# A change to a kernel

A Trainium2 kernel in raw Bass. Each change is traced through the code before it is run; then its result is given, and at the end why.

## The inputs

The reference program's inputs, by name, type and shape:

~~~text
x: float32 [2, 1024, 256]
ctx_1024: float32 [2, 77, 256]
L0_xattn_w_q: float32 [256, 256]
L0_xattn_w_k: float32 [256, 256]
L0_xattn_w_v: float32 [256, 256]
L0_xattn_w_o: float32 [256, 256]
L0_ffn_gate_w: float32 [8, 256]
L0_ffn_w1: float32 [8, 256, 256]
L0_ffn_w2: float32 [8, 256, 256]
L0_ffn_w3: float32 [8, 256, 256]
L0_ffn_sw1: float32 [256, 256]
L0_ffn_sw2: float32 [256, 256]
L0_ffn_sw3: float32 [256, 256]
L0_ffn_expert_bias: float32 [8]
~~~

## The kernel

This version passes the check below. Parts that the changes do not touch are left out, as marked.

~~~python
import numpy as np
import concourse.bass as bass
from concourse import mybir
F32 = mybir.dt.float32
F32R = mybir.dt.float32r
BF16 = mybir.dt.bfloat16
I32 = mybir.dt.int32
U32 = mybir.dt.uint32
ALU = mybir.AluOpType
ACT = mybir.ActivationFunctionType
AXX = mybir.AxisListType.X
P = 128
BATCH, SEQ, DIM = 2, 1024, 256
KEYS, HEADS = 77, 16
HD = DIM // HEADS
TOKENS = BATCH * SEQ
TILES = TOKENS // P
TILES_PER_BATCH = SEQ // P
KT = DIM // P
EXPERTS, TOPK = 8, 2
EPS = 1e-5
BANK = 512
HEADS_PER_BANK = 4
BANK_COLS = HEADS_PER_BANK * KEYS
HALF_COLS = HEADS * KEYS // 2
# ... lines 26 to 36 stand in the diff
SPLIT_BESIDE = {2: 6, 3: 7, 4: 8, 13: 9, 17: 10, 21: 11, 25: 12, 48: 13, 49: 14, 50: 15}
HOME = (2, 3, 0, 1, 4, 5, 2, 3, 4, 5, 2, 3, 4, 5, 2, 3)
UP = 2 * DIM
EW = KT * UP + KT * DIM
# ... lines 41 to 47 left out
PART = 512
PARTS = (EXPERTS + 1) * EW // PART
PART_ORDER = tuple(range(EXPERTS * EW // PART, PARTS)) + tuple(range(EXPERTS * EW // PART))
SHARED_PARTS = EW // PART
STAGES = 4
PIECE = 256
GROUPS = ((0, 4), (4, 4), (8, 2), (10, 2), (12, 2), (14, 2))
# ... lines 55 to 59 left out
SUM_GROUPS = ((0, 2), (2, 2), (4, 2), (6, 2), (8, 1), (9, 2), (11, 2), (13, 2), (15, 1))
LOGIT_COL, COUNT_COL = DIM, DIM + 32
RANK_COL, PEAK_COL = DIM, DIM
# ... lines 63 to 70 stand in the diff
            return g
    return None
CHOICE, MASKS, PLACES = 4, 5, 6
def group_of(t):
    return max(g for g, (first, _) in enumerate(GROUPS) if first <= t)
# ... lines 76 to 83 left out
def need(eng, semaphore, value):
    if value > 0:
        eng.wait_ge(semaphore, value)
def live(t):
    return 0 <= t < TILES
def parts_at(i):
    if not 0 <= i - SPLIT_FROM < len(SPLIT_PARTS):
        return []
    done = sum(SPLIT_PARTS[:i - SPLIT_FROM])
    return list(range(done, done + SPLIT_PARTS[i - SPLIT_FROM]))
def cols(n, width=DIM):
    return bass.ds(n * width, width)
def v3(t, a):
    return t.rearrange("p (a b) -> p a b", a=a)
def layer_kernel(nc, x, xt, ctxt, wqt, wkt, wvt, wot, gatet, bias, wffn, out):
    def sb(name, n, dt=F32):
        return nc.alloc_sbuf_tensor(name, [P, n], dt)
# ... lines 101 to 103 left out
    value_rows = nc.dram_tensor("value_rows", [BATCH, HEADS * KEYS, HD], F32, kind="Internal").ap()
    x_t = x2_t = sb("x_t", TILES * DIM)
    rows = sb("rows", ROW_BUFS * ROW)
    wk, wv = rows[:, 0:KT * DIM], rows[:, KT * DIM:2 * KT * DIM]
    early = 2 * KT * DIM
    ctx_t = rows[:, early:early + KT * BATCH * KEYS]
    early += KT * BATCH * KEYS
    k_raw_hi = rows[:, early:early + 2 * BATCH * KEYS].bitcast(F32R)
    early += 2 * BATCH * KEYS
    k_raw_lo = rows[:, early:early + 2 * BATCH * KEYS].bitcast(F32R)
# ... lines 114 to 121 stand in the diff
    w_hi = sb("w_hi", (EXPERTS + 1) * EW, F32R)
# ... lines 123 to 129 stand in the diff
    val_mask = sb("val_mask", VN)
    upper = sb("upper", P, BF16)
    ones = sb("ones", P, BF16)
# ... lines 133 to 139 left out
    stats1, mv1, rstd1 = sb("stats1", 6), sb("mv1", 2 * TILES), sb("rstd1", TILES)
    ve1, ve2 = sb("ve1", TILES), sb("ve2", TILES)
    minus_half = sb("minus_half", 1)
# ... lines 143 to 153 stand in the diff
    chosen, ranks2, dest_f = (sb(n, 4 * TOPK) for n in ("chosen", "ranks2", "dest_f"))
    mask = sb("mask", TILES * EXPERTS, BF16)
    mask_sum = sb("mask_sum", (len(GROUPS) + 1) * EXPERTS, BF16)
# ... lines 157 to 163 left out
    homes = [[v[:, a:a + DIM] for v in pair] for pair, a in (
        ((x2_hi, x2_lo), 0), ((x2_hi, x2_lo), DIM), ((k_hi, k_lo), 0), ((k_hi, k_lo), DIM),
        ((k_hi, k_lo), 2 * BANK_COLS), ((k_hi, k_lo), 2 * BANK_COLS + DIM))]
    shared_hi, shared_lo = ([homes[home][half] for home in HOME] for half in range(2))
    act_s, hid = sb("act_s", DIM), sb("hid", 2 * DIM)
    h_hi, h_lo = sb("h_hi", DIM, F32R), sb("h_lo", DIM, F32R)
    v_raw = hid[0:KEYS, 0:BATCH * DIM]
    v_rows = v_rows0[:, :], act_s[:, 0:CHUNKS * HD]
    is_mine, shares = sb("is_mine", TOPK), sb("shares", TOPK)
    share, place = sb("share", TILES_B), sb("place", TILES_B, I32)
    list_rows = probs[:, 0:LIST_BUFS * ROW]
    y_rows = probs_t[:, 0:2 * DIM]
    passed = probs_t[:, 2 * DIM:2 * DIM + TILES_B * EXPERTS]
    passed_n = probs_t[:, 2 * DIM + TILES_B * EXPERTS:2 * DIM + 2 * TILES_B * EXPERTS]
    sum_tiles = w_hi[:, 0:TILES * TOPK * DIM].bitcast(F32).rearrange("p (t w) -> p t w", t=TILES)
    psum = nc.alloc_psum_tensor("psum", [P, 8 * BANK], F32)
    bank = [psum[:, n * BANK:(n + 1) * BANK] for n in range(8)]
    o_b, q_b, a_b, r_b = bank[4:8]
    hidden_b, ht_b, y_b = (bank[1], bank[0]), bank[3], bank[2]
    score_view = (psum[:, 0:4 * BANK].rearrange("p (g c) -> p g c", g=4)[:, :, 0:BANK_COLS]
                  .rearrange("p g (h k) -> p g h k", k=KEYS))
    s = {name: nc.alloc_semaphore(name) for name in (
        "x0_in x1_in x2_in x3_in xt0_in xt1_in xt2_in xt3_in ctx_in wk_in wq_in wv_in wo_in gate_in bias_in "
        "w_in0 w_in1 w_in2 w_in3 split_hi split_lo "
# ... lines 188 to 194 stand in the diff
        "b_added b_y b_mine b_share b_meta b_out0 b_out1 "
        "c_in0 c_in1 c_in2 c_in3 c_in4 c_in5 c_in6 c_in7 c_in8 c_pool c_first c_sum c_out").split()}
    w_in, scat = [s[f"w_in{n}"] for n in range(STAGES)], [s[f"scat{n}"] for n in range(ROW_BUFS)]
    b_in, b_out = [s[f"b_in{n}"] for n in range(LIST_BUFS)], [s["b_out0"], s["b_out1"]]
    c_in = [s[f"c_in{n}"] for n in range(len(SUM_GROUPS))]
    links_of = [2 + 2 * n + 6 for _, n in GROUPS]
    links_before = [sum(links_of[:g]) for g in range(len(GROUPS))]
    with nc.Block() as block:
        @block.sync
        def _(sp):
            x_tiles = x.rearrange("(t p) d -> p t d", p=P)
            resid_tiles = resid[:, :].rearrange("p (t d) -> p t d", d=DIM)
            xt_tiles, turned = xt.rearrange("p (t d) -> p t d", d=DIM), v3(x_t[:, :], TILES)
# ... lines 208 to 214 left out
            for b in range(BATCH):
                to = v3(v_rows[b], CHUNKS)
                sp.dma_start(to[:, 0:WHOLE_CHUNKS, :], value_rows[b, 0:WHOLE_CHUNKS * P, :]
                             .rearrange("(c p) d -> p c d", p=P)).then_inc(s[f"v_in{b}"], 16)
                sp.dma_start(to[0:CHUNK_REST, WHOLE_CHUNKS, :],
# ... lines 220 to 223 left out
            for n, part in enumerate(PART_ORDER):
# ... lines 225 to 227 left out
                need(sp, s["split_lo"], (n - STAGES + 1) * (PART // PIECE))
# ... lines 229 to 240 left out
            for j in range(TILES_B):
                row = sp.value_load(row_i[0:1, j:j + 1], min_val=0, max_val=EXPERTS * REGION)
                need(sp, s["b_t_ps"], j - LIST_BUFS + 1)
                need(sp, s["b_meta"], j - LIST_BUFS + 1)
# ... lines 245 to 250 left out
            for n, (t, tiles) in enumerate(SUM_GROUPS):
                sp.dma_start(sum_tiles[:, t:t + tiles, :], token_tiles[:, t:t + tiles, :]).then_inc(c_in[n], 16)
            out_tiles = out.rearrange("(t p) d -> p t d", p=P)
            for n, (t, tiles) in enumerate(SUM_GROUPS):
# ... lines 255 to 258 left out
        def _(pool):
            fills = ((ident, 0.0), (head_of, 1.0), (mean_of, 1.0 / DIM), (val_mask, 1.0), (upper, 1.0), (ones, 1.0),
                     (silu_table, 0.0), (ones_e, 1.0), (minus_half, -0.5), (row_max, 0.0), (v_rows0, 0.0), (act_s, 0.0))
            for t, value in fills:
                pool.memset(t[:, :], value).then_inc(s["filled"], 1)
            pool.memset(probs[:, HEADS * KEYS:PCOLS], 0.0).then_inc(s["filled"], 1)
# ... lines 265 to 270 left out
            def cut(t, op, fill, base, pattern, per_partition):
                pool.affine_select(out=t, in_=t, compare_op=op, fill=fill, base=base, pattern=[pattern],
                                   channel_multiplier=per_partition).then_inc(s["masked"], 1)
            cut(ident[:, :], ALU.not_equal, 1.0, 0, [-1, P], 1)
            cut(head_of[:, :], ALU.is_ge, 0.0, 0, [-HD, 2 * HEADS_PER_BANK], 1)
            pool.wait_ge(s["masked"], 2)
            cut(head_of[:, :], ALU.is_ge, 0.0, HD - 1, [HD, 2 * HEADS_PER_BANK], -1)
# ... lines 278 to 289 stand in the diff
                need(pool, s["pads_done"], 1 if a else 0)
                pool.memset(pad_rows[:, a:b], value).then_inc(s["pads_done"], 1)
            for a, extra in ((ID_EVEN, 0), (ID_ODD, P)):
# ... lines 293 to 298 left out
            def norm_scale(t):
                pool.wait_ge(s["ln2_step"], 4 * (t + 1))
                pool.tensor_tensor(rstd2[:, t:t + 1], ve2[:, t:t + 1], minus_half[:, :],
                                   ALU.pow).then_inc(s["rstd2_done"], 1)
                pool.wait_ge(s["rstd2_done"], 2 * t + 1)
                pool.tensor_tensor(shift2[:, t:t + 1], minus_mean[:, t:t + 1], rstd2[:, t:t + 1],
                                   ALU.mult).then_inc(s["rstd2_done"], 1)
            def scatter(t):
                slot = t % ROW_BUFS
                pool.wait_ge(s["dest_done"], group_of(t) + 1)
                for k in range(TOPK):
                    n = t * TOPK + k
# ... lines 311 to 316 stand in the diff
                    to = bass.ds(PART_ORDER[n] * PART + piece * PIECE, PIECE)
                    of = bass.ds((n % STAGES) * PART + piece * PIECE, PIECE)
                    pool.tensor_tensor(w_lo[:, to], w_stage[:, of], w_hi[:, to].bitcast(F32),
# ... lines 320 to 325 stand in the diff
                for n in parts[:2]:
                    low_part(n)
                if live(i - 2):
                    norm_scale(i - 2)
                if live(i + 1):
# ... lines 331 to 336 stand in the diff
            scatter(10)
            norm_scale(TILES - 1)
            scatter(11)
# ... lines 340 to 343 left out
            for j in range(TILES_B):
                par = j % 2
                pool.wait_ge(s["b_y"], j + 1)
                pool.indirect_dma_start(
                    results, bass.IndirectOffsetOnAxis(ap=place[:, j:j + 1], axis=0),
                    y_rows[:, cols(par)], None).then_inc(b_out[par], 16)
            for g in range(POOL_SUMS):
# ... lines 351 to 353 left out
                for u in range(tiles):
                    pool.tensor_tensor(x2_t[:, cols(t + u)], rows_b[:, u, 0:DIM], rows_b[:, u, DIM:],
                                       ALU.add).then_inc(s["c_pool"], 1)
# ... lines 357 to 363 stand in the diff
            def copied(to, source, ready, value, done):
                act.wait_ge(s[ready], value)
                act.activation(to, source, ACT.Copy).then_inc(s[done], 1)
            act.wait_ge(s["k_ps"], 1)
            act.activation(k_raw_hi, r_b[:, 0:2 * BATCH * KEYS], ACT.Copy,
                           scale=float(HD) ** -0.5).then_inc(s["k_high"], 1)
            def peaks(i):
                copied(peak_t[:, :], q_b[:, PEAK_COL:PEAK_COL + P], "peak_ps", i + 1, "peak_out")
            def exponentials(i, g):
# ... lines 373 to 378 stand in the diff
            def probs_out(i, g):
                n = min(BANK, PCOLS - BANK * g)
                copied(probs_t[:, BANK * g:BANK * g + n], bank[TURNED_BANK[g]][:, 0:n], "pt_ps", 3 * i + g + 1, "pt_out")
# ... lines 382 to 386 left out
            def tokens_t(t):
                copied(x2_t[:, cols(t)], r_b[:, 0:DIM], "t2_ps", t + 1, "t2_out")
            def logits(t):
                g = group_ending(t)
                if g is not None:
                    act.wait_ge(s["gate_ps"], t + 1)
                    n = GROUPS[g][1] * EXPERTS
                    act.activation(th[:, 0:n], r_b[:, LOGIT_COL:LOGIT_COL + n], ACT.Tanh,
                                   scale=0.5).then_inc(s["tanh_g"], 1)
            def normed_rows(t):
                slot = t % ROW_BUFS
                act.wait_ge(s["rstd2_done"], 2 * t + 2)
                need(act, scat[slot], 16 * TOPK * (t // ROW_BUFS))
                act.activation(rows[:, slot * ROW:slot * ROW + DIM], resid[:, cols(t)], ACT.Identity,
                               scale=rstd2[:, t:t + 1], bias=shift2[:, t:t + 1]).then_inc(s["xn2_done"], 1)
            def shared_high(t):
# ... lines 403 to 406 left out
                elif HOME[t] >= 2:
                    act.wait_ge(s["s_ps"], TILES_PER_BATCH * (HOME[t] // 2))
# ... lines 409 to 422 left out
            def step_b(n):
                copied(h_hi[:, :], ht_b[:, 0:DIM], "b_ht_ps", n + 1, "b_h_high")
# ... lines 425 to 431 left out
                if shared_tile(n) is None:
                    j = n - EARLY
                    act.wait_ge(s["b_y_ps"], n + 1)
                    need(act, b_out[j % 2], (j - j % 2) * 8)
                    act.activation(y_rows[:, cols(j % 2)], y_b[:, 0:DIM], ACT.Copy,
                                   scale=share[:, j:j + 1]).then_inc(s["b_y"], 1)
            copied(q_hi[:, :], q_b[:, 0:DIM], "q_ps", 1, "q_high")
            copied(v_raw, o_b[0:KEYS, 0:BATCH * DIM], "v_ps", 1, "v_out")
            act.wait_ge(s["v_out"], 1)
            act.dma_start(value_rows.rearrange("b (h k) d -> k b h d", k=KEYS),
                          v_raw.rearrange("k (b h d) -> k b h d", b=BATCH, d=HD)).then_inc(s["v_stored"], 16)
            for i in range(TILES):
                if live(i - 3):
                    normed_rows(i - 3)
                if live(i - 4):
# ... lines 447 to 453 left out
                exponentials(i, 1)
                if live(i + 1):
                    copied(q_hi[:, :], q_b[:, 0:DIM], "q_ps", i + 2, "q_high")
# ... lines 457 to 463 stand in the diff
            tokens_t(TILES - 4)
            normed_rows(TILES - 3)
            act.activation(silu_table[:, :], silu_table[:, :], ACT.Silu)
            shared_high(4)
            shared_high(5)
# ... lines 469 to 475 stand in the diff
            copied(h_hi[:, :], ht_b[:, 0:DIM], "b_ht_ps", 1, "b_h_high")
            normed_rows(TILES - 1)
# ... lines 478 to 480 left out
            copied(h_hi[:, :], ht_b[:, 0:DIM], "b_ht_ps", 2, "b_h_high")
# ... lines 482 to 484 left out
        @block.vector
        def _(dve):
# ... lines 487 to 498 stand in the diff
                        tt(v3(part[:, cols(b * 2 + half, BANK_COLS)], HEADS_PER_BANK),
                           raw[:, cols(half * BATCH + b, KEYS)].bitcast(F32).unsqueeze(1)
                           .to_broadcast([P, HEADS_PER_BANK, KEYS]),
                           head_mask[:, :].unsqueeze(2).to_broadcast([P, HEADS_PER_BANK, KEYS]),
                           ALU.mult).then_inc(s["k_masked"], 1)
# ... lines 504 to 511 left out
            def stats_variance(t):
                dve.wait_ge(s["ln1_step"], 3 * t + 2)
                ts(ve1[:, t:t + 1], mv1[:, 2 * t + 1:2 * t + 2], EPS, None, ALU.add).then_inc(s["ln1_step"], 1)
            def residual(t):
                x1 = resid[:, cols(t)]
                dve.wait_ge(s["o_ps"], t + 1)
                tt(x1, x1, a_b[:, 0:DIM], ALU.add).then_inc(s["x1_done"], 1)
                dve.wait_ge(s["x1_done"], t + 1)
                dve.bn_stats(stats2[:, :], x1).then_inc(s["ln2_step"], 1)
            def residual_mean(t):
                dve.wait_ge(s["ln2_step"], 4 * t + 1)
                dve.bn_aggr(mv2[:, 2 * t:2 * t + 2], stats2[:, :]).then_inc(s["ln2_step"], 1)
            def residual_variance(t):
# ... lines 525 to 537 stand in the diff
            def route_choice(g):
                n, done, w = GROUPS[g][1], links_before[g], GROUPS[g][1] * EXPERTS
                step = s["route_step"]
# ... lines 541 to 543 left out
                ts(score[:, 0:w], th[:, 0:w], 0.5, 0.5, ALU.mult, ALU.add).then_inc(step, 1)
                dve.wait_ge(step, done + 1)
                tt(v3(ranked[:, 0:w], n), v3(score[:, 0:w], n),
                   bias_b[:, :].unsqueeze(1).to_broadcast([P, n, EXPERTS]), ALU.add).then_inc(step, 1)
                dve.wait_ge(step, done + 2)
                for u in range(n):
                    dve.max(top8[:, cols(u, EXPERTS)], ranked[:, cols(u, EXPERTS)]).then_inc(step, 1)
                for u in range(n):
                    dve.wait_ge(step, done + 3 + u)
                    dve.max_index(top8_i[:, cols(u, EXPERTS)], top8[:, cols(u, EXPERTS)],
                                  ranked[:, cols(u, EXPERTS)]).then_inc(step, 1)
            def route_masks(g):
                first, n = GROUPS[g]
                slot, done, w = first % ROW_BUFS, links_before[g] + 2 + 2 * n, n * EXPERTS
                meta = rows[:, slot * ROW:(slot + n) * ROW].rearrange("p (t c) -> p t c", t=n)
                hot = onehot[:, 0:2 * w].rearrange("p (t k e) -> p t k e", t=n, k=TOPK)
                step = s["route_step"]
                dve.wait_ge(step, done)
                dve.wait_ge(s["xn2_done"], first + n)
                dve.tensor_copy(v3(chosen[:, 0:n * TOPK], n),
                                v3(top8_i[:, 0:w], n)[:, :, 0:TOPK]).then_inc(step, 1)
                dve.wait_ge(step, done + 1)
                tt(hot, iota_e[:, :].unsqueeze(1).unsqueeze(1).to_broadcast([P, n, TOPK, EXPERTS]),
                   v3(chosen[:, 0:n * TOPK], n).unsqueeze(3).to_broadcast([P, n, TOPK, EXPERTS]),
                   ALU.is_equal).then_inc(step, 1)
                dve.wait_ge(step, done + 2)
                tt(picked[:, 0:2 * w].rearrange("p (t k e) -> p t k e", t=n, k=TOPK), hot,
                   v3(score[:, 0:w], n).unsqueeze(2).to_broadcast([P, n, TOPK, EXPERTS]),
                   ALU.mult).then_inc(step, 1)
                tt(v3(mask[:, first * EXPERTS:first * EXPERTS + w], n), hot[:, :, 0, :], hot[:, :, 1, :],
                   ALU.add).then_inc(step, 1)
                dve.wait_ge(step, done + 4)
                dve.tensor_reduce(meta[:, :, SCORE:SCORE + TOPK],
                                  picked[:, 0:2 * w].rearrange("p (t k e) -> p t k e", t=n, k=TOPK),
                                  axis=AXX, op=ALU.add).then_inc(step, 1)
                with nc.allow_low_precision(reason="counts of at most sixteen are exact in bf16"):
                    dve.tensor_reduce(mask_sum[:, cols(g + 1, EXPERTS)],
                                      mask[:, 0:first * EXPERTS + w].rearrange("p (t e) -> p e t", e=EXPERTS),
                                      axis=AXX, op=ALU.add).then_inc(step, 1)
            def ranks_picked(g):
                first, n = GROUPS[g]
                w = n * EXPERTS
                hot = onehot[:, 0:2 * w].rearrange("p (t k e) -> p t k e", t=n, k=TOPK)
                to = picked_r[:, 0:2 * w].rearrange("p (t k e) -> p t k e", t=n, k=TOPK)
                dve.wait_ge(s["rank_ps"], g + 1)
                tt(to, hot, v3(a_b[:, RANK_COL:RANK_COL + w], n).unsqueeze(2)
                   .to_broadcast([P, n, TOPK, EXPERTS]), ALU.mult).then_inc(s["rank_read"], 1)
            def placed(g):
                first, n = GROUPS[g]
                slot, w = first % ROW_BUFS, n * EXPERTS
                meta = rows[:, slot * ROW:(slot + n) * ROW].rearrange("p (t c) -> p t c", t=n)
                to = picked_r[:, 0:2 * w].rearrange("p (t k e) -> p t k e", t=n, k=TOPK)
                dve.tensor_copy(meta[:, :, EXPERT:EXPERT + TOPK], v3(chosen[:, 0:n * TOPK], n)).then_inc(s["place_step"], 1)
                dve.wait_ge(s["rank_read"], g + 1)
                dve.tensor_reduce(v3(ranks2[:, 0:n * TOPK], n), to, axis=AXX, op=ALU.add).then_inc(s["place_step"], 1)
                dve.tensor_copy(meta[:, :, ID_EVEN:ID_ODD + 1],
                                ids[:, first:first + n].unsqueeze(2).to_broadcast([P, n, 2])).then_inc(s["place_step"], 1)
                dve.wait_ge(s["place_step"], 4 * g + 3)
                stt(dest_f[:, 0:n * TOPK], chosen[:, 0:n * TOPK], float(REGION), ranks2[:, 0:n * TOPK],
                    ALU.mult, ALU.add).then_inc(s["place_step"], 1)
                dve.wait_ge(s["place_step"], 4 * g + 4)
                dve.tensor_copy(dest[:, first * TOPK:(first + n) * TOPK],
                                dest_f[:, 0:n * TOPK]).then_inc(s["dest_done"], 1)
            def shared_low(t):
                dve.wait_ge(s["x2_high"], t + 1)
                tt(shared_lo[t], x2_t[:, cols(t)], shared_hi[t].bitcast(F32),
                   ALU.subtract).then_inc(s["x2_low"], 1)
            dve.wait_ge(s["masked"], 1)
            dve.tensor_reduce(head_row[:, :], ident[:, :].rearrange("p (g j) -> p j g", g=4)[:, 0:HEADS_PER_BANK, :],
                              axis=AXX, op=ALU.add).then_inc(s["head_rows"], 1)
            dve.wait_ge(s["head_rows"], 1)
            ts(v3(of_head[:, :], HEADS_PER_BANK), head_row[:, :].unsqueeze(2)
               .to_broadcast([P, HEADS_PER_BANK, KEYS]), -1.0, None, ALU.mult).then_inc(s["head_rows"], 1)
            dve.wait_ge(s["k_high"], 1)
# ... lines 618 to 624 stand in the diff
            keys(0)
            query_low(0)
            stats_first(0)
            stats_mean(0)
            stats_variance(0)
            for i in range(TILES):
# ... lines 631 to 633 left out
                dve.tensor_reduce(v3(row_max[:, :], 4)[:, :, 0:HEADS_PER_BANK], score_view,
                                  axis=AXX, op=ALU.max).then_inc(s["maxed"], 1)
                if live(i - 2):
                    residual(i - 2)
                    residual_mean(i - 2)
                    residual_variance(i - 2)
# ... lines 640 to 662 stand in the diff
                if g is not None:
                    route_choice(g)
                for t in SHARED_SPLIT.get(i, ()):
                    shared_low(t)
            def x_low(j):
                par = j % 2
                dve.wait_ge(s["b_x_high"], j + 1)
                tt(x2_lo[:, cols(par)], q_b[:, 0:DIM], x2_hi[:, cols(par)].bitcast(F32),
                   ALU.subtract).then_inc(s["b_x_low"], 1)
            def hidden(n):
                par = n % 2
                dve.wait_ge(s["b_silu"], n + 1)
                need(dve, s["b_ht_ps"], n - 1)
                to, up = hid[:, cols(par)], hidden_b[par][:, DIM:2 * DIM]
                if shared_tile(n) is not None:
                    tt(to, act_s[:, :], up, ALU.mult).then_inc(s["b_hid"], 1)
                else:
                    j = n - EARLY
                    stt(to, up, share[:, j:j + 1], act_s[:, :], ALU.mult, ALU.mult).then_inc(s["b_hid"], 1)
            def h_low(n):
                dve.wait_ge(s["b_h_high"], n + 1)
                tt(h_lo[:, :], ht_b[:, 0:DIM], h_hi[:, :].bitcast(F32), ALU.subtract).then_inc(s["b_h_low"], 1)
            def shared_added(n):
                dve.wait_ge(s["b_y_ps"], n + 1)
                acc = resid[:, cols(shared_tile(n))]
                tt(acc, acc, y_b[:, 0:DIM], ALU.add).then_inc(s["b_added"], 1)
# ... lines 689 to 694 left out
            def my_share(j):
                a = (j % LIST_BUFS) * ROW
                dve.wait_ge(s["b_mine"], j + 1)
                tt(shares[:, :], is_mine[:, :], list_rows[:, a + SCORE:a + SCORE + TOPK],
                   ALU.mult).then_inc(s["b_share"], 1)
                a += (ID_EVEN, ID_ODD)[j % 2]
                tt(place[:, j:j + 1], list_rows[:, a:a + 1], is_mine[:, 1:2], ALU.add).then_inc(s["b_share"], 1)
                dve.wait_ge(s["b_share"], 2 * (j + 1))
                tt(share[:, j:j + 1], shares[:, 0:1], shares[:, 1:2], ALU.add).then_inc(s["b_meta"], 1)
# ... lines 704 to 718 left out
                    shared_added(n)
            before, before_last, last = range(len(GROUPS) - 3, len(GROUPS))
            residual(TILES - 2)
# ... lines 722 to 728 stand in the diff
            shared_low(5)
            hidden(0)
            route_choice(before_last)
            residual(TILES - 1)
            residual_mean(TILES - 1)
# ... lines 734 to 740 left out
            route_choice(last)
            shared_added(0)
            h_low(1)
            route_masks(last)
# ... lines 745 to 748 left out
            ranks_picked(last)
            placed(last)
# ... lines 751 to 754 left out
            tt(v3(over[:, :], EXPERTS), counts[:, :].unsqueeze(2).to_broadcast([P, EXPERTS, TILES]),
               iota_m[:, :].unsqueeze(1).to_broadcast([P, EXPERTS, TILES]), ALU.is_gt).then_inc(table, 1)
            step_b(3)
            dve.wait_ge(table, 2)
            dve.tensor_reduce(n_tiles[:, :], v3(over[:, :], EXPERTS), axis=AXX, op=ALU.add).then_inc(table, 1)
            dve.wait_ge(table, 3)
            dve.tensor_tensor_scan(end_tile[:, :], ones_e[:, :], n_tiles[:, :], 0.0,
                                   ALU.mult, ALU.add).then_inc(table, 1)
            dve.wait_ge(table, 4)
            tt(v3(passed, TILES_B), iota_j[:, :].unsqueeze(2).to_broadcast([P, TILES_B, EXPERTS]),
               end_tile[:, :].unsqueeze(1).to_broadcast([P, TILES_B, EXPERTS]), ALU.is_ge).then_inc(table, 1)
            step_b(4)
            dve.wait_ge(table, 5)
            dve.tensor_reduce(expert_f[:, :], v3(passed, TILES_B), axis=AXX, op=ALU.add).then_inc(table, 1)
            tt(v3(passed_n, TILES_B), v3(passed, TILES_B),
               n_tiles[:, :].unsqueeze(1).to_broadcast([P, TILES_B, EXPERTS]), ALU.mult).then_inc(table, 1)
            dve.wait_ge(table, 7)
            dve.tensor_reduce(before_f[:, :], v3(passed_n, TILES_B), axis=AXX, op=ALU.add).then_inc(table, 1)
            dve.wait_ge(table, 8)
            tt(row_f[:, :], iota_j[:, :], before_f[:, :], ALU.subtract).then_inc(table, 1)
            dve.wait_ge(table, 9)
            ts(before_f[:, :], expert_f[:, :], float(REGION), None, ALU.mult).then_inc(table, 1)
            dve.wait_ge(table, 10)
            stt(row_f[:, :], row_f[:, :], float(P), before_f[:, :], ALU.mult, ALU.add).then_inc(table, 1)
            dve.wait_ge(table, 11)
            ts(row_i[:, :], row_f[:, :], float(EXPERTS * REGION), None, ALU.min).then_inc(table, 1)
            ts(column_i[:, :], expert_f[:, :], float(EXPERTS - 1), float(EW), ALU.min, ALU.mult).then_inc(table, 1)
            def summed(g):
                t, tiles = SUM_GROUPS[g]
                acc, rows_b = v3(resid[:, :], TILES)[:, t:t + tiles, :], sum_tiles[:, t:t + tiles, :]
                if g < POOL_SUMS:
                    dve.wait_ge(s["c_pool"], t + tiles)
                    dve.wait_ge(s["b_added"], t + tiles)
                    tt(acc, acc, v3(x2_t[:, :], TILES)[:, t:t + tiles, :], ALU.add).then_inc(s["c_sum"], 1)
# ... lines 789 to 791 left out
                tt(acc, acc, rows_b[:, :, 0:DIM], ALU.add).then_inc(s["c_first"], 1)
                dve.wait_ge(s["c_first"], g - POOL_SUMS + 1)
                tt(acc, acc, rows_b[:, :, DIM:], ALU.add).then_inc(s["c_sum"], 1)
# ... lines 795 to 801 left out
        def _(pe):
            mm = pe.matmul
# ... lines 804 to 808 left out
            def transposed(to, source):
                for kt in range(KT):
                    last = pe.transpose(to[:, cols(kt, P)], source[:, cols(kt, P)], ident[:, :])
                return last
            def values():
                pe.wait_ge(s["wv_in"], 16)
                for b in range(BATCH):
                    for kt in range(KT):
                        last = mm(o_b[0:KEYS, cols(b)], ctx_t[:, cols(kt * BATCH + b, KEYS)], wv[:, cols(kt)],
                                  start=kt == 0, stop=kt == KT - 1)
                last.then_inc(s["v_ps"], 1)
            def queries(t):
# ... lines 821 to 823 left out
                need(pe, s["q_low"], t)
                for half in range(2):
                    for kt in range(KT):
                        last = mm(q_b[:, cols(half, P)], wq_c[:, kt * DIM + half * P:kt * DIM + (half + 1) * P],
                                  x_t[:, t * DIM + kt * P:t * DIM + (kt + 1) * P], start=kt == 0, stop=kt == KT - 1)
                last.then_inc(s["q_ps"], 1)
            def scores(t):
                batch = t // TILES_PER_BATCH
                pe.wait_ge(s["q_low"], t + 1)
                if t % TILES_PER_BATCH == 0:
                    pe.wait_ge(s["k_masked"], 4 * (batch + 1))
                for half in range(2):
                    need(pe, s["pt_out"], 3 * t + half - 1)
                    for r in range(2):
                        band = slice(64 * r, 64 * r + 64)
                        q = [v[band, cols(half, P)] for v in (q_hi, q_lo)]
                        k = [v[band, cols(batch * 2 + half, BANK_COLS)] for v in (k_hi, k_lo)]
                        last = product(bank[2 * r + half][:, 0:BANK_COLS], q, k, group=False)
                last.then_inc(s["s_ps"], 1)
            def peaks(t):
                pe.wait_ge(s["maxed"], t + 1)
                pe.transpose(q_b[:, PEAK_COL:PEAK_COL + P], row_max[:, :], ident[:, :]).then_inc(s["peak_ps"], 1)
            def shifted(t):
# ... lines 847 to 849 left out
                for g in range(4):
                    tile = slice(32 * g, 32 * (g + 1))
                    last = mm(bank[g][:, 0:BANK_COLS], peak_t[tile, :], of_head[tile, :], start=False, stop=True,
                              skip_group_check=True)
                last.then_inc(s["shifted"], 1)
            def probs_transposed(t, lo, hi):
                for c in range(lo, hi):
# ... lines 857 to 882 stand in the diff
                last.then_inc(s["o_ps"], 1)
            def normed_transposed(t):
                pe.wait_ge(s["xn2_done"], t + 1)
                g = group_of(t)
                if GROUPS[g][0] == t:
                    need(pe, s["tanh_g"], g)
                slot = t % ROW_BUFS
                transposed(r_b, rows[:, slot * ROW:slot * ROW + DIM]).then_inc(s["t2_ps"], 1)
            def gates(t):
# ... lines 892 to 894 left out
                a = LOGIT_COL + (t - GROUPS[group_of(t)][0]) * EXPERTS
                for kt in range(KT):
                    last = mm(r_b[:, a:a + EXPERTS], x2_t[:, t * DIM + kt * P:t * DIM + (kt + 1) * P],
                              gate[:, cols(kt, EXPERTS)], start=kt == 0, stop=kt == KT - 1)
                last.then_inc(s["gate_ps"], 1)
            def ranks(g):
                first, n = GROUPS[g]
                pe.wait_ge(s["x1_done"], PROJECTED[g])
                w = n * EXPERTS
                pe.wait_ge(s["route_step"], links_before[g] + links_of[g])
                mm(a_b[:, RANK_COL:RANK_COL + w], upper[:, :], mask[:, first * EXPERTS:first * EXPERTS + w],
                   start=True, stop=False)
                if g:
                    mm(v3(a_b[:, RANK_COL:RANK_COL + w], n), ones[:, :],
                       mask_sum[:, cols(g, EXPERTS)].unsqueeze(1).to_broadcast([P, n, EXPERTS]),
                       start=False, stop=False)
                for u in range(n - 1):
                    left = n - 1 - u
                    last = mm(v3(a_b[:, RANK_COL + (u + 1) * EXPERTS:RANK_COL + w], left), ones[:, :],
                              mask[:, cols(first + u, EXPERTS)].unsqueeze(1).to_broadcast([P, left, EXPERTS]),
                              start=False, stop=u == n - 2)
                last.then_inc(s["rank_ps"], 1)
            def counted():
                mm(r_b[:, COUNT_COL:COUNT_COL + EXPERTS], ones[:, :],
                   mask_sum[:, cols(len(GROUPS), EXPERTS)]).then_inc(s["counts_ps"], 1)
            pe.wait_ge(s["filled"], 3)
            for _ in range(WARM_UP):
                mm(bank[0][:, 0:P], mean_of[:, :], mean_of[:, :])
            pe.wait_ge(s["ctx_in"], 16)
            pe.wait_ge(s["wk_in"], 16)
            for half in range(2):
                for kt in range(KT):
                    last = mm(r_b[:, cols(half, BATCH * KEYS)],
                              wk[:, kt * DIM + half * P:kt * DIM + (half + 1) * P],
                              ctx_t[:, cols(kt, BATCH * KEYS)], start=kt == 0, stop=kt == KT - 1)
            last.then_inc(s["k_ps"], 1)
            pe.wait_ge(s["wq_in"], 16)
            for kt in range(KT):
                last = mm(a_b[:, 0:DIM], mean_of[:, :], wq[:, cols(kt)], start=kt == 0, stop=kt == KT - 1)
            last.then_inc(s["mean_ps"], 1)
            pe.wait_ge(s["centred"], 1)
            queries(0)
            values()
# ... lines 938 to 950 stand in the diff
                    ranks(g)
                if live(i + 1):
                    queries(i + 1)
                if live(i - 4):
                    gates(i - 4)
# ... lines 956 to 962 stand in the diff
                    normed_transposed(i - 3)
                if live(i - 1):
                    projected(i - 1)
            def rows_transposed(j):
                need(pe, s["b_x_low"], j)
# ... lines 968 to 974 left out
            def gate_up(n, column):
# ... lines 976 to 982 left out
                for kt in range(KT):
                    last = product(hidden_b[n % 2], [v[:, cols(kt, P)] for v in x],
                                   [v[:, bass.ds(column + kt * UP, UP)] for v in (w_hi, w_lo)],
                                   start=kt == 0, stop=kt == KT - 1)
                last.then_inc(s["b_h_ps"], 1)
# ... lines 988 to 991 left out
            def down(n, column):
                pe.wait_ge(s["b_h_low"], n + 1)
                for kt in range(KT):
                    last = product(y_b[:, 0:DIM], [v[:, cols(kt, P)] for v in (h_hi, h_lo)],
                                   [v[:, bass.ds(column + KT * UP + kt * DIM, DIM)] for v in (w_hi, w_lo)],
                                   start=kt == 0, stop=kt == KT - 1)
                last.then_inc(s["b_y_ps"], 1)
            def step_b(n):
# ... lines 1000 to 1008 left out
                if n + 3 < ITEMS:
                    ahead[0] = first_column(n + 3)
# ... lines 1011 to 1023 stand in the diff
            gate_up(1, shared)
            gates(TILES - 2)
# ... lines 1026 to 1028 left out
            ranks(len(GROUPS) - 2)
# ... lines 1030 to 1034 left out
            ranks(len(GROUPS) - 1)
# ... lines 1036 to 1041 left out
_OUT = ((BATCH, SEQ, DIM), "float32")
def _partition_first(w_t):
    n = w_t.shape[-1]
    return np.ascontiguousarray(w_t.reshape(KT, P, n).transpose(1, 0, 2).reshape(P, KT * n))
def kernel(**inputs):
# ... lines 1047 to 1052 left out
    def expert(w1, w3, w2):
        up = _partition_first(np.concatenate([w1.T, w3.T], axis=1))
        return np.concatenate([up, _partition_first(w2.T)], axis=1)
# ... lines 1056 to 1076 left out
~~~

## The check

Each version is built for the chip and then run in the instruction-level simulator with its race detector on. The run must end, and the outputs must be finite and agree with the reference within bounds. A version can fail by a data race, a semaphore race, a deadlock, NaN or inf, wrong values, a read of memory that it has not written, or a refusal by the build. The simulator fills memory that was never written with NaN and refuses most reads of bytes that still belong to an earlier tile.

## Change 1, to the kernel above

~~~diff
--- before.py
+++ after.py
@@ -26,11 +26,16 @@
 CHUNKS = -(-HEADS * KEYS // P)
 WHOLE_CHUNKS, CHUNK_REST = divmod(HEADS * KEYS, P)
 PCOLS = CHUNKS * P
-VHEADS = 3
-VN = CHUNKS * VHEADS
+VHEADS = 4
 VW = VHEADS * HD
-HV = HD + 1
-VALUE_SPLIT = 8
+WINDOWS = HEADS // VHEADS
+WINDOW_OF = tuple(P * c // KEYS // VHEADS for c in range(CHUNKS))
+STRADDLING = tuple(c for c in range(CHUNKS) if min(P * c + P - 1, HEADS * KEYS - 1) // KEYS // VHEADS > WINDOW_OF[c])
+VALUE_PAIRS = tuple((c, WINDOW_OF[c]) for c in range(CHUNKS)) + tuple((c, WINDOW_OF[c] + 1) for c in STRADDLING)
+VN = len(VALUE_PAIRS) * VHEADS
+VALUE_ORDER = (((0, 0), (2, 1), (1, 0), (3, 1), (2, 0)),
+               ((4, 2), (4, 1), (5, 2), (7, 3), (6, 2), (7, 2)),
+               ((8, 3), (9, 3)))
 SPLIT_FROM, SPLIT_PARTS = 2, (3, 3, 3, 3, 3, 3, 3, 2, 2, 2)
 SCATTERS = {10: (0,), 11: (1,), 12: (2, 3), 14: (4, 5), 15: (6, 7)}
 SHARED_SPLIT = {12: (0, 1), 14: (2, 3)}
@@ -63,8 +68,6 @@
 TABLE_LINKS = 13
 WARM_UP = 7
 TURNED_BANK = (0, 2, 3)
-def head_base(c):
-    return min(P * c // KEYS, HEADS - VHEADS)
 def group_ending(t):
     for g, (first, n) in enumerate(GROUPS):
         if first + n - 1 == t:
@@ -114,8 +117,7 @@
     early += 2 * BATCH * KEYS
     assert early <= ROW_BUFS * ROW
     wq_c, wo = (sb(n, KT * DIM) for n in ("wq_c", "wo"))
-    attn_both = sb("attn_both", 2 * DIM)
-    wq, attn, attn_t = attn_both[:, :], attn_both[:, 0:DIM], attn_both[:, DIM:2 * DIM]
+    attn_t, inv_e, inv_b = (sb(n, DIM) for n in ("attn_t", "inv_e", "inv_b"))
     gate = sb("gate", KT * EXPERTS)
     bias_b = sb("bias_b", EXPERTS)
     w_stage = sb("w_stage", STAGES * PART)
@@ -123,7 +125,7 @@
     w_lo = sb("w_lo", (EXPERTS + 1) * EW, F32R)
     k_hi = sb("k_hi", BATCH * 2 * BANK_COLS, F32R)
     k_lo = sb("k_lo", BATCH * 2 * BANK_COLS, F32R)
-    vals = sb("vals", BATCH * VN * HV)
+    vals = sb("vals", VN * HD)
     ident = sb("ident", P)
     mean_of = sb("mean_of", P)
     head_of, head_mask = sb("head_of", 2 * HEADS_PER_BANK), sb("head_mask", HEADS_PER_BANK)
@@ -143,11 +145,12 @@
     stats2, mv2, rstd2 = sb("stats2", 6), sb("mv2", 2 * TILES), sb("rstd2", TILES)
     shift2, minus_mean = sb("shift2", TILES), sb("minus_mean", TILES)
     q_hi, q_lo = sb("q_hi", DIM, F32R), sb("q_lo", DIM, F32R)
-    row_max, row_inv = sb("row_max", P), sb("row_inv", HEADS)
+    row_max, row_sum, row_inv = sb("row_max", P), sb("row_sum", HEADS), sb("row_inv", HEADS)
     peak_t, of_head = sb("peak_t", P, F32R), sb("of_head", BANK_COLS, F32R)
     head_row = sb("head_row", HEADS_PER_BANK)
     v_rows0 = sb("v_rows0", CHUNKS * HD)
     probs, probs_t = sb("probs", PCOLS), sb("probs_t", PCOLS)
+    wq = probs[:, 0:KT * DIM]
     th, score, ranked, top8 = (sb(n, 4 * EXPERTS) for n in ("th", "score", "ranked", "top8"))
     top8_i = sb("top8_i", 4 * EXPERTS, U32)
     onehot, picked, picked_r = (sb(n, 4 * TOPK * EXPERTS) for n in ("onehot", "picked", "picked_r"))
@@ -188,7 +191,7 @@
         "filled masked pads_done k_ps k_high k_low k_masked head_rows v_ps v_out v_stored v_in0 v_in1 v_done "
         "mean_ps centred "
         "ln1_step rstd1_done q_ps q_high q_low s_ps maxed peak_ps peak_out shifted exped pt_ps pt_out "
-        "pv_ps inv_done normed at_ps at_out o_ps x1_done ln2_step rstd2_done xn2_done "
+        "pv_ps summed inv_done inv_wide spread_ps spread_out weighted o_ps x1_done ln2_step rstd2_done xn2_done "
         "t2_ps t2_out gate_ps tanh_g route_step rank_ps rank_read place_step dest_done "
         "scat0 scat1 scat2 scat3 scat4 scat5 scat6 scat7 counts_ps counted table_step pad_out "
         "x2_high x2_low b_in0 b_in1 b_in2 b_in3 b_t_ps b_x_high b_x_low b_h_ps b_silu b_hid b_ht_ps b_h_high b_h_low b_y_ps "
@@ -278,12 +281,11 @@
             pool.wait_ge(s["masked"], 3)
             pool.tensor_tensor(head_mask[:, :], head_of[:, 0:HEADS_PER_BANK], head_of[:, HEADS_PER_BANK:],
                                ALU.add).then_inc(s["masked"], 1)
-            for c in range(CHUNKS):
-                cut(val_mask[:, cols(c, VHEADS)], ALU.is_ge, 0.0, P * c - KEYS * head_base(c),
-                    [-KEYS, VHEADS], 1)
-            pool.wait_ge(s["masked"], 4 + CHUNKS)
-            for c in range(CHUNKS):
-                cut(val_mask[:, cols(c, VHEADS)], ALU.is_ge, 0.0, KEYS * head_base(c) + KEYS - 1 - P * c,
+            for n, (c, w) in enumerate(VALUE_PAIRS):
+                cut(val_mask[:, cols(n, VHEADS)], ALU.is_ge, 0.0, P * c - KEYS * VHEADS * w, [-KEYS, VHEADS], 1)
+            pool.wait_ge(s["masked"], 4 + len(VALUE_PAIRS))
+            for n, (c, w) in enumerate(VALUE_PAIRS):
+                cut(val_mask[:, cols(n, VHEADS)], ALU.is_ge, 0.0, KEYS * VHEADS * w + KEYS - 1 - P * c,
                     [KEYS, VHEADS], -1)
             cut(upper[:, :], ALU.is_ge, 0.0, -1, [1, P], -1)
             for a, b, value in ((0, ROW, 0.0), (EXPERT, EXPERT + TOPK, -1.0)):
@@ -311,6 +313,11 @@
                     pool.indirect_dma_start(
                         lists, bass.IndirectOffsetOnAxis(ap=dest[:, n:n + 1], axis=0),
                         rows[:, cols(slot, ROW)], None).then_inc(scat[slot], 16)
+            def inverse_widened(t):
+                pool.wait_ge(s["inv_done"], t + 1)
+                need(pool, s["spread_ps"], t)
+                pool.tensor_copy(v3(inv_e[:, :], HEADS), row_inv[:, :].unsqueeze(2)
+                                 .to_broadcast([P, HEADS, HD])).then_inc(s["inv_wide"], 1)
             def low_part(n):
                 pool.wait_ge(s["split_hi"], n + 1)
                 for piece in range(PART // PIECE):
@@ -320,6 +327,8 @@
                                        ALU.subtract).then_inc(s["split_lo"], 1)
             query_scale(0)
             for i in range(TILES):
+                if live(i - 1):
+                    inverse_widened(i - 1)
                 for t in SCATTERS.get(i, ()):
                     scatter(t)
                 parts = parts_at(i)
@@ -331,6 +340,7 @@
                     query_scale(i + 1)
                 for n in parts[2:]:
                     low_part(n)
+            inverse_widened(TILES - 1)
             scatter(8)
             norm_scale(TILES - 2)
             scatter(9)
@@ -357,7 +367,7 @@
         @block.scalar
         def _(act):
             act.dma_start(ctx_t, ctxt).then_inc(s["ctx_in"], 16)
-            act.dma_start(wq[:, :], wqt).then_inc(s["wq_in"], 16)
+            act.dma_start(wq, wqt).then_inc(s["wq_in"], 16)
             act.dma_start(wv, wvt).then_inc(s["wv_in"], 16)
             act.dma_start(gate[:, :], gatet).then_inc(s["gate_in"], 16)
             act.dma_start(bias_b[:, :], bias.partition_broadcast(P)).then_inc(s["bias_in"], 16)
@@ -373,6 +383,7 @@
                 if g == 0:
                     act.wait_ge(s["shifted"], i + 1)
                     act.wait_ge(s["rstd1_done"], i + 1)
+                need(act, s["summed"], 2 * i - 1 + g)
                 act.activation(v3(probs[:, cols(g, HALF_COLS)], 2),
                                v3(psum[:, 2 * g * BANK:2 * (g + 1) * BANK], 2)[:, :, 0:BANK_COLS],
                                ACT.Exp, scale=rstd1[:, i:i + 1]).then_inc(s["exped"], 1)
@@ -457,7 +468,7 @@
                 if live(i - 4):
                     logits(i - 4)
                 if live(i - 1):
-                    copied(attn_t[:, :], a_b[:, 0:DIM], "at_ps", i, "at_out")
+                    copied(inv_b[:, :], a_b[:, 0:DIM], "spread_ps", i, "spread_out")
                 probs_out(i, 0)
                 probs_out(i, 1)
                 probs_out(i, 2)
@@ -469,7 +480,7 @@
             tokens_t(TILES - 3)
             silu(0)
             normed_rows(TILES - 2)
-            copied(attn_t[:, :], a_b[:, 0:DIM], "at_ps", TILES, "at_out")
+            copied(inv_b[:, :], a_b[:, 0:DIM], "spread_ps", TILES, "spread_out")
             logits(TILES - 3)
             tokens_t(TILES - 2)
             silu(1)
@@ -487,12 +498,15 @@
             tt, stt, ts = dve.tensor_tensor, dve.scalar_tensor_tensor, dve.tensor_scalar
             def values(b):
                 dve.wait_ge(s[f"v_in{b}"], 32)
-                to = v3(vals[:, cols(b, VN * HV)], VN)
-                source = v3(v_rows[b], CHUNKS)
-                for h in range(VHEADS):
-                    tt(to[:, h::VHEADS, 0:HD], source, val_mask[:, h::VHEADS].unsqueeze(2)
-                       .to_broadcast([P, CHUNKS, HD]), ALU.mult).then_inc(s["v_done"], 1)
-                dve.tensor_copy(to[:, :, HD:HV], val_mask[:, :].unsqueeze(2)).then_inc(s["v_done"], 1)
+                need(dve, s["pv_ps"], b * TILES_PER_BATCH)
+                to, source = v3(vals[:, :], len(VALUE_PAIRS)), v3(v_rows[b], CHUNKS)
+                heads = v3(val_mask[:, :], len(VALUE_PAIRS))
+                for a, n, first, step in ((0, CHUNKS, 0, 1),) + tuple(
+                        (CHUNKS + m, 1, c, 1) for m, c in enumerate(STRADDLING)):
+                    shape = [P, n, VHEADS, HD]
+                    tt(to[:, a:a + n, :].rearrange("p c (h d) -> p c h d", h=VHEADS),
+                       source[:, first:first + n, :].unsqueeze(2).to_broadcast(shape),
+                       heads[:, a:a + n, :].unsqueeze(3).to_broadcast(shape), ALU.mult).then_inc(s["v_done"], 1)
             def keys(b):
                 for half in range(2):
                     for raw, part in ((k_raw_hi, k_hi), (k_raw_lo, k_lo)):
@@ -525,13 +539,20 @@
                 dve.wait_ge(s["ln2_step"], 4 * t + 2)
                 ts(ve2[:, t:t + 1], mv2[:, 2 * t + 1:2 * t + 2], EPS, None, ALU.add).then_inc(s["ln2_step"], 1)
                 ts(minus_mean[:, t:t + 1], mv2[:, 2 * t:2 * t + 1], -1.0, None, ALU.mult).then_inc(s["ln2_step"], 1)
-            def divided(t):
-                heads = v3(o_b[:, 0:HEADS * HV], HEADS)
+            def sums(t, g):
+                half = HEADS // 2
+                dve.wait_ge(s["exped"], 2 * t + g + 1)
+                need(dve, s["inv_done"], t)
+                dve.tensor_reduce(row_sum[:, cols(g, half)], v3(probs[:, cols(g, HALF_COLS)], half),
+                                  axis=AXX, op=ALU.add).then_inc(s["summed"], 1)
+            def inverse(t):
+                dve.wait_ge(s["summed"], 2 * t + 2)
+                need(dve, s["inv_wide"], t)
+                dve.reciprocal(row_inv[:, :], row_sum[:, :]).then_inc(s["inv_done"], 1)
+            def weighted(t):
                 dve.wait_ge(s["pv_ps"], t + 1)
-                dve.reciprocal(row_inv[:, :].unsqueeze(2), heads[:, :, HD:HV]).then_inc(s["inv_done"], 1)
-                dve.wait_ge(s["inv_done"], t + 1)
-                tt(v3(attn[:, :], HEADS), heads[:, :, 0:HD],
-                   row_inv[:, :].unsqueeze(2).to_broadcast([P, HEADS, HD]), ALU.mult).then_inc(s["normed"], 1)
+                dve.wait_ge(s["spread_out"], t + 1)
+                tt(attn_t[:, :], o_b[:, 0:DIM], inv_b[:, :], ALU.mult).then_inc(s["weighted"], 1)
             def query_low(t):
                 dve.wait_ge(s["q_high"], t + 1)
                 tt(q_lo[:, :], q_b[:, 0:DIM], q_hi[:, :].bitcast(F32), ALU.subtract).then_inc(s["q_low"], 1)
@@ -618,7 +639,7 @@
             stt(k_raw_lo, r_b[:, 0:2 * BATCH * KEYS], float(HD) ** -0.5, k_raw_hi.bitcast(F32),
                 ALU.mult, ALU.subtract).then_inc(s["k_low"], 1)
             dve.wait_ge(s["mean_ps"], 1)
-            tt(v3(wq_c[:, :], KT), v3(wq[:, :], KT), a_b[:, 0:DIM].unsqueeze(1).to_broadcast([P, KT, DIM]),
+            tt(v3(wq_c[:, :], KT), v3(wq, KT), a_b[:, 0:DIM].unsqueeze(1).to_broadcast([P, KT, DIM]),
                ALU.subtract).then_inc(s["centred"], 1)
             dve.wait_ge(s["masked"], 4)
             dve.wait_ge(s["k_low"], 1)
@@ -640,23 +661,27 @@
                 placing = group_ending(i - PLACES)
                 if placing is not None:
                     ranks_picked(placing)
-                if live(i - 1):
-                    divided(i - 1)
                 if live(i + 1):
                     stats_first(i + 1)
                 g = group_ending(i - MASKS)
                 if g is not None:
                     route_masks(g)
+                sums(i, 0)
                 if live(i + 1):
                     query_low(i + 1)
                     stats_mean(i + 1)
                     stats_variance(i + 1)
+                if live(i - 1):
+                    weighted(i - 1)
+                sums(i, 1)
+                inverse(i)
+                if i == TILES_PER_BATCH:
+                    values(1)
                 if i == 0:
-                    dve.wait_ge(s["masked"], 4 + 2 * CHUNKS)
+                    dve.wait_ge(s["masked"], 4 + 2 * len(VALUE_PAIRS))
                     values(0)
                 if i == 1:
                     keys(1)
-                    values(1)
                 if placing is not None:
                     placed(placing)
                 g = group_ending(i - CHOICE)
@@ -722,7 +747,7 @@
             residual_mean(TILES - 2)
             residual_variance(TILES - 2)
             route_masks(before)
-            divided(TILES - 1)
+            weighted(TILES - 1)
             ranks_picked(before)
             placed(before)
             shared_low(4)
@@ -857,26 +882,31 @@
                     last = pe.transpose(bank[TURNED_BANK[c // 4]][:, cols(c % 4, P)], probs[:, cols(c, P)], ident[:, :])
                     if c % 4 == 3 or c == CHUNKS - 1:
                         last.then_inc(s["pt_ps"], 1)
-            def attended(t, lo=0, hi=CHUNKS):
+            def attended(t, groups):
                 batch = t // TILES_PER_BATCH
-                if t % TILES_PER_BATCH == 0:
-                    pe.wait_ge(s["v_done"], (VHEADS + 1) * (batch + 1))
-                for c in range(lo, hi):
-                    if c % 4 == 0:
-                        pe.wait_ge(s["pt_out"], 3 * t + c // 4 + 1)
-                    last = mm(o_b[:, head_base(c) * HV:(head_base(c) + VHEADS) * HV],
-                              probs_t[:, cols(c, P)], vals[:, cols(batch * CHUNKS + c, VHEADS * HV)],
-                              start=c == 0, stop=c == CHUNKS - 1, skip_group_check=True)
-                if hi == CHUNKS:
+                for n in groups:
+                    if n == 0:
+                        need(pe, s["weighted"], t)
+                        if t % TILES_PER_BATCH == 0:
+                            pe.wait_ge(s["v_done"], (1 + len(STRADDLING)) * (batch + 1))
+                    pe.wait_ge(s["pt_out"], 3 * t + n + 1)
+                    for c, w in VALUE_ORDER[n]:
+                        pair = VALUE_PAIRS.index((c, w))
+                        first = c == min(a for a, b in VALUE_PAIRS if b == w)
+                        last = mm(o_b[VW * (w % 2):VW * (w % 2 + 1), cols(w // 2, P)], vals[:, cols(pair, VW)],
+                                  probs_t[:, cols(c, P)], start=first, stop=False, skip_group_check=True)
+                if groups[-1] == 2:
                     last.then_inc(s["pv_ps"], 1)
-            def attn_transposed(t):
-                pe.wait_ge(s["normed"], t + 1)
+            def inverse_spread(t):
+                pe.wait_ge(s["inv_wide"], t + 1)
                 need(pe, s["x1_done"], t)
-                transposed(a_b, attn).then_inc(s["at_ps"], 1)
+                for half in range(2):
+                    last = pe.transpose(a_b[:, cols(half, P)], inv_e[:, cols(half, P)], ident[:, :])
+                last.then_inc(s["spread_ps"], 1)
             def projected(t):
                 if t == 0:
                     pe.wait_ge(s["wo_in"], 16)
-                pe.wait_ge(s["at_out"], t + 1)
+                pe.wait_ge(s["weighted"], t + 1)
                 for kt in range(KT):
                     last = mm(a_b[:, 0:DIM], attn_t[:, cols(kt, P)], wo[:, cols(kt)],
                               start=kt == 0, stop=kt == KT - 1)
@@ -938,13 +968,13 @@
             for i in range(TILES):
                 scores(i)
                 if live(i - 1):
-                    attended(i - 1, 0, VALUE_SPLIT)
+                    attended(i - 1, (0, 1))
                 if i == 0:
                     pe.wait_ge(s["masked"], 1)
                     pe.wait_ge(s["filled"], 17)
                 peaks(i)
                 if live(i - 1):
-                    attended(i - 1, VALUE_SPLIT, CHUNKS)
+                    attended(i - 1, (2,))
                 shifted(i)
                 g = group_ending(i - PLACES)
                 if g is not None:
@@ -956,7 +986,7 @@
                 pe.wait_ge(s["exped"], 2 * i + 1)
                 probs_transposed(i, 0, 4)
                 if live(i - 1):
-                    attn_transposed(i - 1)
+                    inverse_spread(i - 1)
                 pe.wait_ge(s["exped"], 2 * i + 2)
                 probs_transposed(i, 4, CHUNKS)
                 if live(i - 3):
@@ -1011,13 +1041,13 @@
                 down(n, column)
             shared = EXPERTS * EW
             pe.wait_ge(s["split_lo"], SHARED_PARTS * (PART // PIECE))
-            attended(TILES - 1)
+            attended(TILES - 1, (0, 1, 2))
             gates(TILES - 4)
             ranks(len(GROUPS) - 3)
             normed_transposed(TILES - 3)
             gate_up(0, shared)
             pe.wait_ge(s["rank_read"], len(GROUPS) - 2)
-            attn_transposed(TILES - 1)
+            inverse_spread(TILES - 1)
             gates(TILES - 3)
             projected(TILES - 1)
             normed_transposed(TILES - 2)
~~~

### Trace

1. Hunks in order.
 - Constants: 3-head strips become four 4-head windows; `VALUE_PAIRS`, `VALUE_ORDER`, `VN`.
 - `head_base` goes.
 - `attn_both` goes; `attn_t`, `inv_e`, `inv_b` come.
 - `vals` holds one batch.
 - `row_sum` comes; `wq` becomes a view of `probs`.
 - Semaphores `normed`, `at_ps`, `at_out` go; `summed`, `inv_wide`, `spread_ps`, `spread_out`, `weighted` come.
 - GpSimd: mask cuts per pair; `inverse_widened`.
 - ScalarE: the exponential waits on `summed`; `inv_b` is copied from `a_b`.
 - VectorE: `values`, `sums`, `inverse`, `weighted`; loop order; the tail swaps `divided` for `weighted`.
 - TensorE: `attended` writes `o_b` transposed; `inverse_spread`; loop and tail.

2. Pairs. `CHUNKS` = 10. `WINDOW_OF` = 0,0,0,1,1,2,2,2,3,3. Chunk 2 covers keys 256..383 (heads 3..4), chunk 4 heads 6..8, chunk 7 heads 11..13, so `STRADDLING` = (2,4,7) and there are 13 pairs. `VN` = 52. `vals` has 832 columns = 13 x 64. `VALUE_ORDER` lists 5+6+2 = 13 pairs, each once, with chunks 0-3, 4-7 and 8-9 matching the three `pt_out` groups.

3. Masks. Pair (2,1) has base 256-308 = -52, so row p passes head h if p-52-77h >= 0, which is key >= 308+77h. The second cut is the upper bound. The counts are 4+13 and 4+26, and VectorE waits for 30. This closes.

4. Do the PSUM groups spoil each other? Windows 0 and 2 use partitions 0-63, windows 1 and 3 use 64-127, all in `o_b`. The Trainium skill's PSUM page says a first matmul clears the written-bits of the whole bank on the quadrants it writes, not the data. Window 0 ends with (2,0) before (4,2) starts window 2. Window 1 ends with (4,1) before (7,3) starts window 3. The (7,3) start touches only quadrants 2 and 3, so window 2 goes on adding. Closed by `VALUE_ORDER`.

5. `wq` in `probs[:, 0:512]`. The memset covers columns from 1232. The weights are read by the mean matmuls and by the centring op, which raises `centred`. `queries(0)` waits on that, and scores, peak and `shifted` follow before `exponentials(0, 0)` overwrites. Ordered.

6. `values`. Operands are [P,10,4,16] and then [P,1,4,16], the same rank as the operands in `route_masks`. There are four `v_done` increments per batch, and `attended` waits 4 and 8. `values(1)` at i = 8 waits `pv_ps` 8; `attended(7)` runs in TensorE trip 8, and its last group precedes `shifted(8)`, so VectorE can reach that point. `act_s` still holds the batch 1 rows because the printed `silu(0)` call comes after the loop.

7. The new chain at trip i = 5. `exponentials(5, 0)` needs `summed` 9 and `exponentials(5, 1)` needs 10, both from `sums(4, ...)`. `inverse(4)` ends VectorE trip 4; GpSimd trip 5 opens with `inverse_widened(4)`; TensorE's `inverse_spread(4)` follows the first four transposes; ScalarE copies `inv_b`; `weighted(4)` in VectorE trip 5 waits `pv_ps` 5 and `spread_out` 5. `projected(4)` ends TensorE trip 5. No wait points back, so the steady state runs.

8. Reuse of buffers. May `inv_b` be overwritten while `weighted(t-1)` reads it? `inverse_spread(t)` needs `x1_done` t, which comes from `residual(t-1)`, behind `projected(t-1)`, behind `weighted(t-1)`. Ordered. `attn_t` is rewritten after `pv_ps` t+1, which TensorE raises after `projected(t-1)`; the skill's TensorE page says matmuls complete in program order. `inv_e`, `row_inv` and `o_b` are held by `spread_ps`, `inv_wide` and `weighted`.

9. A removed order. `attn_transposed(i-1)` waited `normed`, raised after `ranks_picked(placing)` in VectorE order. `inverse_spread(i-1)` waits only `inv_wide` i (from VectorE trip i-1) and `x1_done` i-1 (`residual(i-2)`, before `ranks_picked`). At i = 9, 13 and 15 the read of `a_b[:, RANK_COL:...]` therefore has no printed wait before TensorE writes `a_b[:, 0:256]`. Bytes differ, but the bank is the same, and the skill's PSUM page treats two engines on one bank and quadrant as a collision whatever the columns. The exponential and eight further matmuls or transposes lie between, so an overlap in time is unlikely. A possible fault.

10. The tail. TensorE has:
 `pe.wait_ge(s["rank_read"], len(GROUPS) - 2)`
 `inverse_spread(TILES - 1)`
 The wait is for 4. `rank_read` is raised once per `ranks_picked`. Inside the loop `placing = group_ending(i - PLACES)` with i at most 15 reaches tile 9; groups end at tiles 3, 7, 9, 11, 13, 15, so only groups 0, 1 and 2 are picked there. The count is 3 when the loop ends. The fourth must come from `ranks_picked(before)`, with `before` = 3.

11. VectorE's tail order is `residual(TILES - 2)`, its statistics, `route_masks(before)`, `weighted(TILES - 1)`, `ranks_picked(before)`. Can `weighted(15)` finish first? It has `dve.wait_ge(s["spread_out"], t + 1)`, that is 16. ScalarE's sixteenth increment is `copied(inv_b[:, :], a_b[:, 0:DIM], "spread_ps", TILES, "spread_out")`, which waits `spread_ps` 16. That is raised only by `inverse_spread(15)`, which stands behind the `rank_read` 4 wait on TensorE. So VectorE waits on ScalarE, ScalarE on TensorE, and TensorE on an instruction queued behind VectorE's wait.

12. Does something else break the ring? The loop gives `spread_out` one increment for each i from 1 to 15, so 15. No other printed increment of `rank_read` exists. The old `divided(15)` waited only on `pv_ps` 16, from `attended(15)`, which TensorE issues before the `rank_read` wait, and on `inv_done`, which its own reciprocal raises; so the old order ran. The new wait on `spread_out` closes the cycle.

13. Weighing. The cycle of steps 10 to 12 is met on every schedule, once per run, after the loop. The unordered bank use of step 9 comes earlier but touches different bytes and needs a bank-wide view or a real overlap to be reported. Window arithmetic, accumulation and buffer reuse hold. The forecast is a deadlock: VectorE at `weighted(TILES - 1)`, TensorE at `rank_read` 4 and ScalarE at `spread_ps` 16.

Verdict before the run: it deadlocks (chance of passing: 3 in 100).

### Result

The version failed with a data race.

~~~text
PsumBankConflict: PSUM bank conflict (core 0): PE WRITE(psum) and the earlier DVE READ(psum) both use PSUM bank 6, partitions 0-31, and nothing orders them: the earlier instruction is DVE instruction #162 and engine PE is only synchronized with DVE instructions through #157.
Prior Instruction I-2733 : DVE TensorTensor wait:S[rank_ps]>=1 out=[dt.float32@picked_r_set:[[64, 128], [1, 64]]] in=[dt.float32@onehot_set:[[64, 128], [1, 64]], dt.float32@psum_set+3328:[[4096, 128], [8, 4], [0, 2], [1, 8]]] op=AluOpType.mult  update:S[rank_read]++1
Current Instruction I-4546 :  PE Matmult wait:S[x1_done]>=8 out=[dt.float32@psum_set+3072:[[4096, 128], [1, 128]]] in=[dt.float32@ident_set:[[128, 128], [1, 128]], dt.float32@inv_e_set:[[256, 128], [1, 128]]] start_tensor_calc=True stop_tensor_calc=True is_transpose=True tile_size=(128, 128) tile_position=(0, 0) 
~~~

## Trying a fix

Step 9: PE's transpose waiting `x1_done` 8, `inverse_spread(8)`, writes bank 6 (3072) unordered after DVE #162, `ranks_picked(0)`, reads it (3328). The lost `normed` wait needs a `rank_read` g + 1 wait, also covering i = 13 and 15. Steps 10 to 12's tail cycle needs a swap.

~~~diff
--- before.py
+++ after.py
@@ -748,6 +748,6 @@
             residual_variance(TILES - 2)
             route_masks(before)
+            ranks_picked(before)
             weighted(TILES - 1)
-            ranks_picked(before)
             placed(before)
             shared_low(4)
@@ -987,4 +987,6 @@
                 probs_transposed(i, 0, 4)
                 if live(i - 1):
+                    if g is not None:
+                        pe.wait_ge(s["rank_read"], g + 1)
                     inverse_spread(i - 1)
                 pe.wait_ge(s["exped"], 2 * i + 2)
~~~

`ranks(g)` precedes the new wait on TensorE, and `ranks_picked(g)` precedes `sums(i, 0)` on VectorE, so counts 1, 2 and 3 are reachable and order the bank. In the tail, `ranks_picked(before)` needs only `ranks(3)`; it raises `rank_read` to 4, which frees `inverse_spread(15)`, then `spread_out` 16 and `weighted(15)`. The risk is a second fault after trip 9, in the batch switch or in left-out tail waits that relied on the old order. Chance of passing: 84 in 100.

The patched version passed the check.

The run confirms that the patched version passes: no race is reported and the run ends. Both hunks ran together, so the swap was never tested alone; it was not run on a chip. The patch cures the fault. The added `rank_read` wait stands only in the three trips where `g` is set, and the swap holds `weighted(TILES - 1)` behind `ranks_picked(before)`. It gives up the overlap of that read with the transposes, which was the race, and no part of the change. The printed lines show no other place to mend.

## Why change 1 failed

The deciding rule comes from the race report and agrees with the Trainium skill's PSUM page: two engines on one bank and quadrant must be ordered, even in different columns. Before the change, `attn_transposed(i - 1)` waited on `normed`, which `divided(i - 1)` raised, and VectorE had `divided(i - 1)` queued after `ranks_picked(placing)`.

On a chip an actual overlap raises `PSUM_COLLISION` and damages data; no run here shows whether these two instructions overlap.

The trace in hindsight. Step 9 found the exact place and the first trip, then step 13 ranked it below the tail: "needs a bank-wide view or a real overlap to be reported". That was assumed. The skill page cited in step 9 already counts by bank and quadrant, and the check looks for accesses that nothing orders, so trip 9 comes before anything after the loop.

Step 9 also miscounts the work between: for i = 9 the printed TensorE calls after `ranks` are four matmuls in `queries`, two in `gates` and four transposes, ten in all. The waits printed among them do not order the read.

Steps 10 to 12 describe a second fault that the printed lines support. The first run stopped earlier, so no run has shown that hang. The patched version does not have it: `weighted(TILES - 1)` now follows `ranks_picked(before)`.

To carry over. When a change replaces a wait that also ordered another engine's access to the same PSUM bank, list every access that the old wait covered, and check that some chain of waits still orders each one. Add a wait where none does. An unordered pair whose two accesses both run before a hang can be reported before that hang, even where the columns differ.
